# A change to a kernel

A Trainium2 kernel in raw Bass. Each change is traced through the code before it is run; then its result is given, and at the end why.

## The inputs

From the reference program:

~~~python
kernel_name = 'mk_adaln_d1_jaxref_r8_08b360'
_drawn_inputs = setup_inputs
def setup_inputs(seed: int=0):
    np.random.seed(seed)
    _w = jnp.asarray
    def _L0_attn_setup():
        import jax, jax.numpy as jnp
        import numpy as np
        B, S, HID = (2, 256, 256)
        NH, NKV, HD = (16, 4, 128)
        KV_DIM = NKV * HD
        key = jax.random.key(seed)
        ks = jax.random.split(key, 7)
        sc = 0.02
        return {'hidden_states': jax.random.normal(ks[0], (B, S, HID), dtype=jnp.float32), 'Wq': jax.random.normal(ks[1], (NH * HD, HID), dtype=jnp.float32) * sc, 'Wk': jax.random.normal(ks[2], (KV_DIM, HID), dtype=jnp.float32) * sc, 'Wv': jax.random.normal(ks[3], (KV_DIM, HID), dtype=jnp.float32) * sc, 'Wo': jax.random.normal(ks[4], (HID, NH * HD), dtype=jnp.float32) * sc, 'bo': jnp.zeros((HID,), dtype=jnp.float32)}
    _L0_attn_in = _L0_attn_setup()
    def _L0_ffn_setup():
        import jax, jax.numpy as jnp
        import numpy as np
        HIDDEN = 256
        INTER = 688
        LUT_SIZE = 16
        def _ghost_linear(x, idx, lut):
            w = lut[idx]
            return jnp.einsum('bsh,oh->bso', x, w)
        key = jax.random.key(seed)
        k_x, k_lut, k_g, k_u, k_d = jax.random.split(key, 5)
        x = jax.random.normal(k_x, (2, 512, HIDDEN), dtype=jnp.float32)
        lut = jax.random.normal(k_lut, (LUT_SIZE,), dtype=jnp.float32) * 0.02
        gate_idx = jax.random.randint(k_g, (INTER, HIDDEN), 0, LUT_SIZE, dtype=jnp.int32)
        up_idx = jax.random.randint(k_u, (INTER, HIDDEN), 0, LUT_SIZE, dtype=jnp.int32)
        down_idx = jax.random.randint(k_d, (HIDDEN, INTER), 0, LUT_SIZE, dtype=jnp.int32)
        return {'x': x, 'lut': lut, 'gate_idx': gate_idx, 'up_idx': up_idx, 'down_idx': down_idx}
    _L0_ffn_in = _L0_ffn_setup()
    _L0_c = _w((lambda *s: np.random.randn(*s).astype(np.float32) * 0.05)(4, 256))
    _L0_wmod = _w((lambda *s: np.random.randn(*s).astype(np.float32) * 0.05)(256, 6 * 256) * 256 ** (-0.5))
    _d = {'L0_attn_hidden_states': _L0_attn_in['hidden_states'], 'L0_attn_Wq': _L0_attn_in['Wq'], 'L0_attn_Wk': _L0_attn_in['Wk'], 'L0_attn_Wv': _L0_attn_in['Wv'], 'L0_attn_Wo': _L0_attn_in['Wo'], 'L0_attn_bo': _L0_attn_in['bo'], 'L0_ffn_lut': _L0_ffn_in['lut'], 'L0_ffn_gate_idx': _L0_ffn_in['gate_idx'], 'L0_ffn_up_idx': _L0_ffn_in['up_idx'], 'L0_ffn_down_idx': _L0_ffn_in['down_idx'], 'L0_c': _L0_c, 'L0_wmod': _L0_wmod}
    _x0 = _d['L0_attn_hidden_states']
    _d['L0_attn_hidden_states'] = jax.random.normal(jax.random.fold_in(jax.random.key(seed), 1), (4, 512, 256), dtype=_x0.dtype)
    del _x0
    return _d
def setup_inputs(seed=0):
    import zlib
    import numpy as np
    out = dict(_drawn_inputs(seed))
    spreads = {'L0_attn_bo': (0.0, 0.331)}
    factors = {'L0_attn_Wq': 4.878,
     'L0_attn_Wk': 4.669,
     'L0_attn_Wv': 3.856,
     'L0_attn_Wo': 3.871,
     'L0_ffn_lut': 5.442}
    for name, (base, spread) in spreads.items():
        noise = np.random.default_rng([zlib.crc32(name.encode()), seed]).standard_normal(out[name].shape)
        drawn = base * np.exp(spread * noise) if base else spread * noise
        out[name] = jnp.asarray(drawn.astype(out[name].dtype))
    for name, factor in factors.items():
        out[name] = (out[name] * factor).astype(out[name].dtype)
    return out
~~~

## The kernel

This version passes the check below. Parts that the changes do not touch are left out, as marked.

~~~python
from contextlib import ExitStack
import concourse.bass as bass
from concourse import mybir
F32 = mybir.dt.float32
F16 = mybir.dt.float16
I32 = mybir.dt.int32
ALU = mybir.AluOpType
ACT = mybir.ActivationFunctionType
AX = mybir.AxisListType
P = 128
NB, S, HID = 4, 512, 256
NG, NR, HD = 4, 4, 128
NT = S // P
NC = HID // P
NQ = NG * NR * HD
INTER = 688
FT = -(-INTER // P)
LAST_F = INTER - (FT - 1) * P
LUT = 16
STEPS = NG * NT
EPS = 1e-5
NEG = -3e38
SC = 64.0
GUARD = 0.25
TILE_OF = [3, 0, 2, 1]
OFF = [sum(TILE_OF[m] + 1 for m in range(r)) for r in range(NT)]
KT = sum(t + 1 for t in range(NT))
LAG_PV, LAG_O = 2, 3
PRING = 4
PTRING = 4
RING = 4
CHUNKS = [("k", 0), ("q", 0), ("v", 0), ("q", 1), ("o", 0), ("q", 2), ("o", 1), ("q", 3), ("o", 2), ("o", 3)]
CHUNKS_EARLY = 4
CHUNK_SLOTS = {1: [4], 2: [5], 4: [6], 5: [7], 7: [8], 8: [9]}
CH = NC * 512
HALF = INTER // 2
PIECES = ([("gate", c, h * HALF, HALF, P) for h in range(2) for c in range(NC)]
          + [("up", c, h * HALF, HALF, P) for h in range(2) for c in range(NC)]
          + [("down", f, 0, HID, P if f < FT - 1 else LAST_F) for f in range(FT)])
ON_DVE = [("bit0", 1), ("choose01", 0), ("choose23", 0), ("choose02", 0), ("choose45", 0), ("choose67", 0),
          ("bit1", 1), ("choose46", 0), ("bit2", 1), ("choose04", 0)]
ON_ACT = [(f"pair{k}", 0) for k in range(LUT // 2)] + [("bit3", 0), ("high", -1)]
ACT_LEAD = 5
MASK_BIT = {"choose01": 1, "choose23": 1, "choose45": 1, "choose67": 1, "choose02": 2, "choose46": 2, "choose04": 3}
def in_order(ops, ahead):
    return [(len(ops) * n + k - ahead, op, n + d) for n in range(-1, len(PIECES) + 1) for k, (op, d) in enumerate(ops)
            if 0 <= n + d < len(PIECES)]
DVE_LOOKUPS, ACT_LOOKUPS = in_order(ON_DVE, 0), in_order(ON_ACT, ACT_LEAD)
LOOKUP_BEGIN = min(DVE_LOOKUPS[0][0], ACT_LOOKUPS[0][0])
LOOKUP_END = max(DVE_LOOKUPS[-1][0], ACT_LOOKUPS[-1][0]) + 1
LOOKUP_SLOT = 1
def lookups(ops, s, n):
    quarters, q = NR * (STEPS - LOOKUP_SLOT), NR * (s - LOOKUP_SLOT) + n
    return [o for o in ops if (o[0] - LOOKUP_BEGIN) * quarters // (LOOKUP_END - LOOKUP_BEGIN) == q]
def done(ops, name, piece):
    return [o[1:] for o in ops].index((name, piece)) + 1
LN2_SLOT = 3
LN1_SLOT = 9
def gu_items(w):
    items = [("gu", w, 0, 0)]
    for n in range(1, FT):
        items += [("gu", w, n, 0), ("hh", w, n - 1, 0)]
    return items + [("hh", w, FT - 1, 0)]
def q_items(w, g):
    return [("k", w, g, 0)] + [("q", w, g, h) for h in range(NR)]
def fillers(first, last):
    f = [[] for _ in range(STEPS)]
    def put(slots, items):
        for n, it in enumerate(items):
            f[slots[n * len(slots) // len(items)]].append(it)
    put([0, 1, 2, 3], q_items(0, 1))
    put([4, 5, 6, 7], q_items(0, 2))
    put([5, 6, 7], [("v", 0, 1, t) for t in range(NT)])
    put([8, 9, 10], q_items(0, 3))
    if first:
        put([0, 1], [("mod", 0, 1, 0)] + [("row", 0, b, 0) for b in range(NB)])
        put([1], [("v", 0, 0, t) for t in range(NT)])
    else:
        put([5], [("h2", -1, c, 0) for c in range(NC)])
        put([6, 7, 8, 9, 10], gu_items(-1))
# ... lines 81 to 85 left out
    for s in range(STEPS):
        if not first or s >= LAG_O:
            f[s].append(("o", 0 if s >= LAG_O else -1, (s - LAG_O) % STEPS, 0))
    return f
PROLOGUE = [("mod", 0, 0, 0)] + [("h1", 0, c, 0) for c in range(NC)] + q_items(0, 0)
TAIL = [("h2", 0, c, 0) for c in range(NC)] + gu_items(0) + [("dn", 0, i, 0) for i in range(NT)]
def banks_of(kind):
    return {"gu": 2, "hh": 0}.get(kind, 1)
def share(items, n):
    return [it for k, it in enumerate(items) if -(-(k + 1) * NR // len(items)) - 1 == n]
def back(b, s, k, first):
    if s - k >= STEPS or (first and s < k):
        return None
    return (b, s - k) if s >= k else (b - 1, s - k + STEPS)
def to_transpose(b, s, n, first):
    old = back(b, s, LAG_PV, first)
    return (*old, n) if old and n <= TILE_OF[old[1] % NT] else None
def to_multiply(b, s, n, first):
    return to_transpose(b, s, n - 2, first) if n >= 2 else to_transpose(b, s - 1, n + 2, first) if s else (
        None if first else to_transpose(b - 1, STEPS - 1, n + 2, False))
def to_collect(b, s, n, first):
    for k, at in ((LAG_PV, n), (LAG_PV + 1, n + NR)):
        old = back(b, s, k, first)
        if old and at == TILE_OF[old[1] % NT] + 3:
            return old
    return None
def in_batch(s, j):
    return (s // NT) * KT + OFF[s % NT] + j
def key_tile(b, s, j):
    return b * (NG * KT) + in_batch(s, j)
def block_program(nc, x, wqT, wkT, wvT, woT, bo, lut, gate_iT, up_iT, down_iT, cT, wmod, out):
    with ExitStack() as ctx:
        def sb(name, shape, dt):
            return ctx.enter_context(nc.sbuf_tensor(name, shape, dt))
        def ps(name):
            return ctx.enter_context(nc.psum_tensor(name, [P, 512], F32))
        def sem(name):
            return ctx.enter_context(nc.semaphore(name))
# ... lines 124 to 127 left out
        wffn = {"gate": sb("wg", [P, 2, NC, INTER], F16), "up": sb("wu", [P, 2, NC, INTER], F16),
                "down": sb("wd", [P, 2, FT, HID], F16)}
# ... lines 130 to 165 left out
        half_o = outb[:, :, :].rearrange("p a n -> p (a n)")[:, 0:HALF]
        slot_of = [spare[0:2]] + [[spare[k + 1]] * 2 for k in range(1, 4)] + [spare[5:7], [spare[7]] * 2,
                                                                              [half_t[0]] * 2, [half_o] * 2]
        bits = [[m.bitcast(I32) for m in pair] for pair in (more, [half_t[1]] * 2, [half_x[0]] * 2, [half_x[1]] * 2)]
        lutb = sb("lutb", [P, LUT], F32)
        lutd = sb("lutd", [P, LUT // 2], F32)
        seven = sb("seven", [P, 1], F32)
        cin = sb("cin", [P, NC, NB], F32)
# ... lines 174 to 178 left out
        pt_ps = [ps("pt0"), ps("pt1")]
        ot_ps = [ps("ot0"), ps("ot1")]
        gen = [ps(f"gen{n}") for n in range(RING)]
        ident_set, mask_set, half_set, ident_0, mask_0 = (sem(n) for n in
                                                          ("ident_set", "mask_set", "half_set", "ident_0", "mask_0"))
        c_in, wm1_in, wm_in, lut_in, bo_in = (sem(n) for n in ("c_in", "wm1_in", "wm_in", "lut_in", "bo_in"))
        x_in, x1_in = sem("x_in"), sem("x1_in")
        early_in = [sem(f"early_in{n}") for n in range(CHUNKS_EARLY)]
        stage_in = [sem("stage_in0"), sem("stage_in1")]
        idx_in = [sem("idx_in0"), sem("idx_in1")]
        out_sent = [sem("out_sent0"), sem("out_sent1")]
        c_tanh, c_twice, c_silu, c_rep, mod_mm, mod_out = (sem(n) for n in
                                                           ("c_tanh", "c_twice", "c_silu", "c_rep", "mod_mm", "mod_out"))
        row_mm, row_sgn, row_out = sem("row_mm"), sem("row_sgn"), sem("row_out")
        w_hi, w_lo = sem("w_hi"), sem("w_lo")
        lut_table, lut_dve, lut_act, lut_low, seven_set = (sem(n) for n in
                                                           ("lut_table", "lut_dve", "lut_act", "lut_low", "seven_set"))
        sc_mm, sc_max, sc_exp, p_rs, p_inv, p_norm = (sem(n) for n in
                                                      ("sc_mm", "sc_max", "sc_exp", "p_rs", "p_inv", "p_norm"))
        pt_mm, pt_hi, pt_lo, pv_mm = sem("pt_mm"), sem("pt_hi"), sem("pt_lo"), sem("pv_mm")
        ot_hi, ot_lo, o_mm, o_add = sem("ot_hi"), sem("ot_lo"), sem("o_mm"), sem("o_add")
        q_mm, q_hi, q_lo = sem("q_mm"), sem("q_hi"), sem("q_lo")
        k_mm, k_hi, k_lo = sem("k_mm"), sem("k_hi"), sem("k_lo")
        v_mm, v_hi, v_lo = sem("v_mm"), sem("v_hi"), sem("v_lo")
        ln_stat = [sem("ln1_stat"), sem("ln2_stat")]
        ln_mv = [sem("ln1_mv"), sem("ln2_mv")]
        ln_eps = [sem("ln1_eps"), sem("ln2_eps")]
        ln_rstd = [sem("ln1_rstd"), sem("ln2_rstd")]
        ln_nmr = [sem("ln1_nmr"), sem("ln2_nmr")]
        ln_xn = [sem("ln1_xn"), sem("ln2_xn")]
        h_mm = [sem("h1_mm"), sem("h2_mm")]
        h_f = [sem("h1_f"), sem("h2_f")]
# ... lines 211 to 217 left out
        def chunk_view(kind, g, part):
            if kind == "o":
                return wo[:, part, g * NR:(g + 1) * NR, :]
            return {"q": wq, "k": wk, "v": wv}[kind][:, part, :, g * 512:(g + 1) * 512]
        def chunk_at(n):
            if n < CHUNKS_EARLY:
                return early[:, n * CH:(n + 1) * CH], early_in[n], 16
            m = n - CHUNKS_EARLY
            return stage[:, m % 2, :], stage_in[m % 2], 16 * (m // 2 + 1)
        def chunk_stage(kind, n):
            return chunk_at(n)[0].rearrange("p (a n) -> p a n", a=NR if kind == "o" else NC)
        def batches(eng, slots, tail):
            slots(0, True, False)
            with eng.Fori(1, NB - 1) as b:
                slots(b, False, False)
            slots(NB - 1, False, True)
            tail()
        @block.sync
        def _(sp):
            def load_chunk(n):
# ... lines 238 to 241 left out
                if kind == "o":
                    src = woT[g * NR * HD:(g + 1) * NR * HD, :].rearrange("(h d) n -> d h n", d=HD)
                    dst = dst.rearrange("p (h n) -> p h n", h=NR)
                else:
                    w = {"q": wqT, "k": wkT, "v": wvT}[kind]
                    src = w[:, g * 512:(g + 1) * 512].rearrange("(c p) n -> p c n", p=P)
                    dst = dst.rearrange("p (c n) -> p c n", c=NC)
                sp.dma_start(dst, src).then_inc(there, 16)
            def load_piece(n):
                kind, t, c0, cn, rows = PIECES[n]
                if n >= 2:
                    sp.wait_ge(lut_dve, done(DVE_LOOKUPS, "bit2", n - 2))
                    sp.wait_ge(lut_act, done(ACT_LOOKUPS, "bit3", n - 2))
                src = {"gate": gate_iT, "up": up_iT, "down": down_iT}[kind]
                sp.dma_start(idx[0:rows, n % 2, 0:cn], src[t * P:t * P + rows, c0:c0 + cn]).then_inc(idx_in[n % 2], 16)
            def load_x(b):
                sp.dma_start(xn[0][:, :, :], x[b].rearrange("(t p) n -> p t n", p=P)).then_inc(x_in, 16)
            def store(b, i):
                sp.wait_ge(dn_out, NT * b + i + 1)
                sp.dma_start(out[b, i * P:(i + 1) * P, :], outb[:, i % 2, :]).then_inc(out_sent[i % 2], 16)
# ... lines 262 to 270 left out
            sp.dma_start(bo_row[:, :], bo.rearrange("(o n) -> o n", o=1).broadcast_to([P, HID])).then_inc(bo_in, 16)
            sp.dma_start(lutb[:, :], lut.rearrange("(o n) -> o n", o=1).broadcast_to([P, LUT])).then_inc(lut_in, 16)
            def slots(b, first, last):
                if not last:
# ... lines 275 to 294 left out
            def tail():
                for i in range(NT):
                    store(NB - 1, i)
                for r in range(2):
                    sp.wait_ge(out_sent[r], 16 * NB * NT // 2)
            batches(sp, slots, tail)
        @block.tensor
        def _(pe):
# ... lines 303 to 305 left out
            def bank(sem_read, count):
                n = turn[0] % RING
                if users[n] is not None:
                    pe.wait_ge(*users[n])
                users[n] = (sem_read, count)
                turn[0] += 1
                return gen[n]
            def split_product(dst, pairs, done):
                last = None
                for n, (w, m) in enumerate(pairs):
                    for k, (a, c) in enumerate(((0, 0), (0, 1), (1, 0))):
                        last = pe.matmul(dst, w(a), m(c), start=(n == 0 and k == 0),
                                         stop=(n == len(pairs) - 1 and k == 2))
                last.then_inc(done, 1)
            def scores(b, s, n):
                g, i = s // NT, TILE_OF[s % NT]
                head = NR * (STEPS * b + s) + n
                pe.wait_ge(q_lo, NR * (NG * b + g) + n + 1)
                if n == 0:
                    pe.wait_ge(k_lo, NG * b + g + 1)
                split_product(bank(sc_max, head + 1)[:, 0:(i + 1) * P],
                              [(lambda a: qT[:, g % 2, a, n, i * P:(i + 1) * P],
                                lambda c: kT[:, g % 2, c, 0:(i + 1) * P])], sc_mm)
            def transposes(b, s, j):
                kt = key_tile(b, s, j)
                if j == 0:
                    pe.wait_ge(p_norm, STEPS * b + s + 1)
                ring = in_batch(s, j) % 2
                if not (isinstance(b, int) and kt < 2):
                    pe.wait_ge(pt_lo, kt - 1)
                for n in range(NR):
                    t = pe.transpose(pt_ps[ring][:, n * P:(n + 1) * P],
                                     prob[:, s % PRING, n, j * P:(j + 1) * P], ident[:, :])
                t.then_inc(pt_mm, 1)
            def values(b, s, j):
                g, i = s // NT, TILE_OF[s % NT]
                step = STEPS * b + s
                pe.wait_ge(pt_lo, key_tile(b, s, j) + 1)
                pe.wait_ge(v_lo, 2 * NT * b + NT * (g // 2) + j + 1)
                if j == 0 and not (isinstance(b, int) and step < 2):
                    pe.wait_ge(ot_lo, step - 1)
                ring = in_batch(s, j) % PTRING
                for k, (a, c) in enumerate(((0, 0), (0, 1), (1, 0))):
                    mm = pe.matmul(ot_ps[s % 2][:, :], vS[:, g // 2, a, j, (g % 2) * HD:(g % 2 + 1) * HD],
                                   pT[:, ring, c, :], start=(j == 0 and k == 0), stop=(j == i and k == 2))
                mm.then_inc(pv_mm, 1)
            def out_projection(b, s):
                step, g = STEPS * b + s, s // NT
                pe.wait_ge(ot_lo, step + 1)
                if isinstance(b, int) and b == 0:
                    pe.wait_ge(w_lo, CHUNKS.index(("o", g)) + 1)
                split_product(bank(o_add, step + 1)[:, 0:HID],
                              [(lambda a, n=n: oT[:, s % 2, a, n, :], lambda c, n=n: wo[:, c, g * NR + n, :])
                               for n in range(NR)], o_mm)
            def filler(kind, b, u, v):
                if kind == "o":
                    out_projection(b, u)
                elif kind == "mod":
                    dst = bank(mod_out, 2 * u + 2)
                    pe.wait_ge(wm_in if u else wm1_in, 16)
                    pe.wait_ge(c_silu, 1)
                    for m in range(2):
# ... lines 368 to 384 left out
                elif kind in ("h1", "h2"):
                    which = int(kind == "h2")
                    pe.wait_ge(ln_xn[which], NT * (b + 1))
                    dst = bank(h_f[which], NC * b + u + 1)
# ... lines 389 to 391 left out
                elif kind in ("q", "k"):
                    pe.wait_ge(h_lo[0], NC * (b + 1))
                    if kind == "q":
                        if isinstance(b, int) and b == 0:
                            pe.wait_ge(w_lo, CHUNKS.index(("q", u)) + 1)
                        w, col, lo, count, done = wq, (u * NR + v) * HD, q_lo, NR * (NG * b + u) + v + 1, q_mm
                    else:
                        if isinstance(b, int) and b == 0:
                            pe.wait_ge(w_lo, CHUNKS.index(("k", 0)) + 1)
                        w, col, lo, count, done = wk, u * HD, k_lo, NG * b + u + 1, k_mm
                    split_product(bank(lo, count)[:, :],
                                  [(lambda a, c=c: w[:, a, c, col:col + HD], lambda m, c=c: hT[0][:, m, c, :])
                                   for c in range(NC)], done)
                elif kind == "v":
                    if isinstance(b, int) and b == 0:
                        pe.wait_ge(w_lo, CHUNKS.index(("v", 0)) + 1)
                    pe.wait_ge(h_lo[0], NC * (b + 1))
                    split_product(bank(v_lo, 2 * NT * b + NT * u + v + 1)[:, 0:2 * HD],
                                  [(lambda a, c=c: hT[0][:, a, c, v * P:(v + 1) * P],
                                    lambda m, c=c: wv[:, m, c, u * 2 * HD:(u + 1) * 2 * HD])
                                   for c in range(NC)], v_mm)
                elif kind == "gu":
                    rows = P if u < FT - 1 else LAST_F
                    pe.wait_ge(h_lo[1], NC * (b + 1))
                    pe.wait_ge(lut_low, len(PIECES))
                    for name, read in (("gate", gu_gate), ("up", gu_hid)):
                        dst = bank(read, FT * b + u + 1)
                        w = wffn[name]
                        split_product(dst[0:rows, :],
                                      [(lambda a, c=c: w[:, a, c, u * P:u * P + rows],
                                        lambda m, c=c: hT[1][:, m, c, :]) for c in range(NC)], gu_mm)
                elif kind == "dn":
                    pe.wait_ge(hid_lo, FT * (b + 1))
                    rows = [P if f < FT - 1 else LAST_F for f in range(FT)]
                    split_product(bank(dn_gate, NT * b + u + 1)[:, 0:HID],
                                  [(lambda a, f=f: hidT[0:rows[f], a, f, u * P:(u + 1) * P],
                                    lambda m, f=f: wffn["down"][0:rows[f], m, f, :]) for f in range(FT)], dn_mm)
            pe.wait_ge(ident_set, 1)
            for kind, db, u, v in PROLOGUE:
                filler(kind, db, u, v)
            def attend(b, s, n, first):
                new, old = to_transpose(b, s, n, first), to_multiply(b, s, n, first)
                if new:
                    transposes(*new)
                if old:
                    values(*old)
# ... lines 438 to 453 left out
            def tail():
                for s in range(STEPS, STEPS + LAG_O):
                    for n in range(NR):
                        attend(NB - 1, s, n, False)
                    out_projection(NB - 1, s - LAG_O)
                for kind, _, u, v in TAIL:
                    filler(kind, NB - 1, u, v)
            batches(pe, slots, tail)
        @block.scalar
        def _(act):
            def high(dst, src, ready, count, done, scale=1.0):
                act.wait_ge(ready, count)
                act.activation(dst, src, ACT.Copy, scale=scale).then_inc(done, 1)
            def split_weight(n):
                kind, g = CHUNKS[n]
                dst = chunk_view(kind, g, 0)
                act.wait_ge(*chunk_at(n)[1:])
                act.activation(dst, chunk_stage(kind, n), ACT.Copy, scale=SC).then_inc(w_hi, 1)
            def lookup(op, n):
                kind, t, c0, cn, rows = PIECES[n]
                if op == "high":
                    act.wait_ge(lut_dve, done(DVE_LOOKUPS, "choose04", n))
                    act.activation(wffn[kind][0:rows, 0, t, c0:c0 + cn], slot_of[0][n % 2][0:rows, 0:cn],
                                   ACT.Copy).then_inc(lut_act, 1)
                    return
                freed = {"pair1": "choose01", "pair2": "choose02", "pair3": "choose02", "pair5": "choose45",
                         "pair6": "choose46", "pair7": "choose67", "bit3": "choose04"}
                if n and op in freed:
                    act.wait_ge(lut_dve, done(DVE_LOOKUPS, freed[op], n - 1))
                if n >= 2 and op == "pair4":
                    act.wait_ge(lut_dve, done(DVE_LOOKUPS, "choose04", n - 2))
                if op == "bit3":
                    act.activation(bits[3][0][0:rows, 0:cn], idx[0:rows, n % 2, 0:cn], ACT.Relu,
                                   bias=seven[0:rows, :]).then_inc(lut_act, 1)
                    return
                k = int(op[-1])
                if k == 0:
                    act.wait_ge(lut_dve, done(DVE_LOOKUPS, "bit0", n))
                    if n >= 2:
                        act.wait_ge(lut_low, n - 1)
                act.activation(slot_of[k][n % 2][0:rows, 0:cn], bits[0][n % 2][0:rows, 0:cn], ACT.Identity,
                               bias=lutb[0:rows, 2 * k:2 * k + 1], scale=lutd[0:rows, k:k + 1]).then_inc(lut_act, 1)
            def normalise(which, b, i):
                if i == 0:
                    act.wait_ge(ln_nmr[which], b + 1)
                src = xn[0] if which == 0 else x1
                act.activation(xn[which][:, i, :], src[:, i, :], ACT.Identity, bias=nmr[:, which, i:i + 1],
                               scale=rstd[:, which, i:i + 1]).then_inc(ln_xn[which], 1)
            def filler(kind, b, u, v, turn):
                if kind in ("h1", "h2"):
                    which = int(kind == "h2")
                    act.wait_ge(h_mm[which], NC * b + u + 1)
                    if u == 0 and isinstance(b, int) and b == 0 or which == 1:
                        act.wait_ge(mod_out, 2 * which + 2)
                    if which == 1:
                        act.wait_ge(row_out, NB)
                    act.activation(hf[:, which, u, :], gen[turn][:, :], ACT.Identity,
                                   bias=modT[:, 2 * which, u, bass.ds(b, 1)],
                                   scale=modT[:, 2 * which + 1, u, bass.ds(b, 1)]).then_inc(h_f[which], 1)
                    act.wait_ge(h_f[which], NC * b + u + 1)
                    act.activation(hT[which][:, 0, u, :], hf[:, which, u, :], ACT.Copy).then_inc(h_hi[which], 1)
                elif kind == "q":
                    high(qT[:, u % 2, 0, v, :], gen[turn][:, :], q_mm, NR * (NG * b + u) + v + 1, q_hi, 1 / SC)
                elif kind == "k":
                    high(kT[:, u % 2, 0, :], gen[turn][:, :], k_mm, NG * b + u + 1, k_hi, 1 / SC)
                elif kind == "v":
                    high(vS[:, u, 0, v, :], gen[turn][:, 0:2 * HD], v_mm, 2 * NT * b + NT * u + v + 1, v_hi, 1 / SC)
                elif kind == "gu":
                    rows = P if u < FT - 1 else LAST_F
                    n = FT * b + u
                    act.wait_ge(gu_mm, 2 * n + 2)
                    if u >= 2:
                        act.wait_ge(hid_lo, n - 1)
                    act.activation(act_t[0:rows, u % 2, :], gen[turn][0:rows, :], ACT.Tanh,
                                   scale=0.5 / SC).then_inc(gu_tanh, 1)
                elif kind == "hh":
                    rows = P if u < FT - 1 else LAST_F
                    high(hidT[0:rows, 0, u, :], act_t[0:rows, u % 2, :], gu_hid, FT * b + u + 1, hid_hi)
            act.wait_ge(seven_set, 1)
            act.wait_ge(c_in, 16)
            act.activation(cth[:, :, :], cin[:, :, :], ACT.Tanh, scale=0.5).then_inc(c_tanh, 1)
# ... lines 535 to 544 left out
            def high_probs(b, s, j):
                kt = key_tile(b, s, j)
                ring = in_batch(s, j) % PTRING
                if not (isinstance(b, int) and kt < PTRING):
                    act.wait_ge(pv_mm, kt - PTRING + 1)
                high(pT[:, ring, 0, :], pt_ps[ring % 2][:, :], pt_mm, kt + 1, pt_hi, SC)
            def exponent(b, s, n):
                head = NR * (STEPS * b + s) + n
                keys = (TILE_OF[s % NT] + 1) * P
                act.wait_ge(sc_max, head + 1)
                p = prob[:, s % PRING, n, 0:keys]
                act.activation(p, p, ACT.Exp, bias=nmax[:, s % PRING, n:n + 1], scale=-1.0,
                               accum_out=rsum[:, s % PRING, n:n + 1]).then_inc(sc_exp, 1)
            def high_out(b, s):
                step = STEPS * b + s
                if not (isinstance(b, int) and step < 2):
                    act.wait_ge(o_mm, step - 1)
                high(oT[:, s % 2, 0, :, :], ot_ps[s % 2][:, :].rearrange("p (h n) -> p h n", h=NR),
                     pv_mm, key_tile(b, s, TILE_OF[s % NT]) + 1, ot_hi, 1 / SC)
            def attend(b, s, n, first):
                done, new = to_collect(b, s, n, first), to_transpose(b, s, n, first)
                if done:
                    high_out(*done)
                if new:
                    high_probs(*new)
            def slots(b, first, last):
                fill = fillers(first, last)
                for s in range(STEPS):
# ... lines 573 to 575 left out
                    for n in range(NR):
# ... lines 577 to 586 left out
                        if first:
                            for _, op, m in lookups(ACT_LOOKUPS, s, n):
                                lookup(op, m)
            def tail():
                for s in range(STEPS, STEPS + LAG_O):
                    for n in range(NR):
                        attend(NB - 1, s, n, False)
                    turn[0] += 1
                for i in range(NT):
                    normalise(1, NB - 1, i)
                for kind, _, u, v in TAIL:
                    filler(kind, NB - 1, u, v, turn[0] % RING)
                    turn[0] += banks_of(kind)
            batches(act, slots, tail)
        @block.vector
        def _(dve):
            def hold():
                dve.nop(nofuse=True)
            def low(dst, src, hi, ready, count, done, scale):
                dve.wait_ge(ready, count)
                dve.scalar_tensor_tensor(out=dst, in0=src, scalar=scale, in1=hi,
                                         op0=ALU.mult, op1=ALU.subtract).then_inc(done, 1)
            def split_weight(n):
                kind, g = CHUNKS[n]
                low(chunk_view(kind, g, 1), chunk_stage(kind, n), chunk_view(kind, g, 0), w_hi, n + 1, w_lo, SC)
            def lookup(op, n):
                kind, t, c0, cn, rows = PIECES[n]
                if op.startswith("bit"):
                    k = int(op[-1])
                    if k == 0:
                        dve.wait_ge(idx_in[n % 2], 16 * (n // 2 + 1))
                        if n >= 2:
                            dve.wait_ge(lut_act, done(ACT_LOOKUPS, "pair7", n - 2))
                    elif n:
                        dve.wait_ge(lut_dve, done(DVE_LOOKUPS, {1: "choose67", 2: "choose46"}[k], n - 1))
                    dve.tensor_scalar(bits[k][n % 2][0:rows, 0:cn], idx[0:rows, n % 2, 0:cn], 1 << k, None,
                                      ALU.bitwise_and).then_inc(lut_dve, 1)
                    return
                x, y = int(op[-2]), int(op[-1])
                made = {"choose01": "pair1", "choose23": "pair3", "choose45": "pair5", "choose67": "pair7",
                        "choose04": "bit3"}
                chosen = {"choose01": "bit1", "choose02": "choose23", "choose46": "choose67", "choose04": "choose46"}
                if op in made:
                    dve.wait_ge(lut_act, done(ACT_LOOKUPS, made[op], n))
                if op in chosen:
                    dve.wait_ge(lut_dve, done(DVE_LOOKUPS, chosen[op], n))
                dve.copy_predicated(slot_of[x][n % 2][0:rows, 0:cn], bits[MASK_BIT[op]][n % 2][0:rows, 0:cn],
                                    slot_of[y][n % 2][0:rows, 0:cn]).then_inc(lut_dve, 1)
            def statistics(which, b, i):
                src = xn[0] if which == 0 else x1
                if which == 0 and i == 0:
                    dve.wait_ge(x_in, 16 * (b + 1))
                dve.bn_stats(stats[:, which, i, :], src[:, i, :]).then_inc(ln_stat[which], 1)
                dve.wait_ge(ln_stat[which], NT * b + i + 1)
                hold()
                dve.bn_aggr(mv[:, which, i, :], stats[:, which, i, :]).then_inc(ln_mv[which], 1)
            def variance(which, b):
                dve.wait_ge(ln_mv[which], NT * (b + 1))
                dve.tensor_scalar(mv[:, which, :, 0], mv[:, which, :, 0], -1.0, None, ALU.mult)
                dve.tensor_scalar(mv[:, which, :, 1], mv[:, which, :, 1], EPS, None, ALU.add).then_inc(ln_eps[which], 1)
            def out_add(b, s, turn):
                g, i = s // NT, TILE_OF[s % NT]
                step = STEPS * b + s
                dve.wait_ge(o_mm, step + 1)
                if isinstance(b, int) and b == 0 and s == 0:
                    dve.wait_ge(bo_in, 16)
                if g:
                    dve.wait_ge(o_add, step - NT + 1)
                dve.scalar_tensor_tensor(out=acc[:, i, :], in0=gen[turn][:, 0:HID], scalar=1 / SC,
                                         in1=(acc[:, i, :] if g else bo_row[:, :]),
                                         op0=ALU.mult, op1=ALU.add).then_inc(o_add, 1)
                if g == NG - 1:
                    dve.wait_ge(o_add, step + 1)
                    dve.tensor_tensor(acc[:, i, :], acc[:, i, :], row(b, 0), ALU.mult).then_inc(x1_gate, 1)
                    dve.wait_ge(x1_gate, NT * b + s % NT + 1)
                    if s % NT == 0:
                        dve.wait_ge(x1_in, 16 * (b + 1))
                    dve.tensor_tensor(x1[:, i, :], x1[:, i, :], acc[:, i, :], ALU.add).then_inc(x1_sum, 1)
                    dve.wait_ge(x1_sum, NT * b + s % NT + 1)
                    dve.bn_stats(stats[:, 1, i, :], x1[:, i, :]).then_inc(ln_stat[1], 1)
# ... lines 667 to 669 left out
            def row(b, which):
                return grow[:, bass.ds(b, 1), which, :].rearrange("p o n -> p (o n)")
            def filler(kind, b, u, v, turn):
                if kind == "o":
                    out_add(b, u, turn)
                elif kind == "q":
                    low(qT[:, u % 2, 1, v, :], gen[turn][:, :], qT[:, u % 2, 0, v, :],
                        q_hi, NR * (NG * b + u) + v + 1, q_lo, 1 / SC)
                elif kind == "k":
                    low(kT[:, u % 2, 1, :], gen[turn][:, :], kT[:, u % 2, 0, :], k_hi, NG * b + u + 1, k_lo, 1 / SC)
                elif kind == "v":
                    low(vS[:, u, 1, v, :], gen[turn][:, 0:2 * HD], vS[:, u, 0, v, :],
                        v_hi, 2 * NT * b + NT * u + v + 1, v_lo, 1 / SC)
                elif kind == "mod":
                    dve.wait_ge(mod_mm, u + 1)
                    md = gen[turn][:, 0:2 * NC * NB].rearrange("p (m n) -> p m n", m=2)
                    mt = modT[:, 2 * u:2 * u + 2, :, :].rearrange("p m c b -> p m (c b)")
                    dve.tensor_copy(mt[:, 0, :], md[:, 0, :]).then_inc(mod_out, 1)
                    dve.tensor_scalar(mt[:, 1, :], md[:, 1, :], 1.0, None, ALU.add).then_inc(mod_out, 1)
                elif kind == "row":
                    dve.wait_ge(row_mm, u + 1)
                    sgn, mag = hf[:, 1, 0, :], hf[:, 1, 1, :]
                    dve.tensor_scalar(sgn, gen[turn][:, :], 0.0, 2.0, ALU.is_ge, ALU.mult).then_inc(row_sgn, 1)
                    dve.wait_ge(row_sgn, 4 * u + 1)
                    dve.scalar_tensor_tensor(out=mag, in0=sgn, scalar=-1.0, in1=gen[turn][:, :],
                                             op0=ALU.add, op1=ALU.mult).then_inc(row_sgn, 1)
                    dve.wait_ge(row_sgn, 4 * u + 2)
                    dve.tensor_scalar(mag, mag, GUARD, None, ALU.max).then_inc(row_sgn, 1)
                    dve.wait_ge(row_sgn, 4 * u + 3)
                    dve.scalar_tensor_tensor(out=grow[:, u, :, :].rearrange("p a n -> p (a n)"), in0=sgn, scalar=-1.0,
                                             in1=mag, op0=ALU.add, op1=ALU.mult).then_inc(row_sgn, 1)
                    dve.wait_ge(row_sgn, 4 * u + 4)
                    dve.tensor_scalar(grow[:, u, 1, :], grow[:, u, 1, :], 1 / SC, None, ALU.mult).then_inc(row_out, 1)
                elif kind == "gu":
                    rows = P if u < FT - 1 else LAST_F
                    n = FT * b + u
                    t = act_t[0:rows, u % 2, :]
                    dve.wait_ge(gu_tanh, n + 1)
                    dve.scalar_tensor_tensor(out=t, in0=t, scalar=1.0, in1=gen[turn][0:rows, :],
                                             op0=ALU.add, op1=ALU.mult).then_inc(gu_gate, 1)
                    dve.wait_ge(gu_gate, n + 1)
                    dve.scalar_tensor_tensor(out=t, in0=t, scalar=0.5 / (SC * SC), in1=gen[(turn + 1) % RING][0:rows, :],
                                             op0=ALU.mult, op1=ALU.mult).then_inc(gu_hid, 1)
                elif kind == "dn":
                    n = NT * b + u
                    dve.wait_ge(dn_mm, n + 1)
                    if u >= 2:
                        dve.wait_ge(out_sent[u % 2], 32 * b + 16 * (u // 2))
                    dve.tensor_tensor(outb[:, u % 2, :], gen[turn][:, 0:HID], row(b, 1), ALU.mult).then_inc(dn_gate, 1)
                    dve.wait_ge(dn_gate, n + 1)
                    dve.tensor_tensor(outb[:, u % 2, :], outb[:, u % 2, :], x1[:, u, :], ALU.add).then_inc(dn_out, 1)
            dve.wait_ge(c_tanh, 1)
            dve.scalar_tensor_tensor(out=cth[:, :, :], in0=cth[:, :, :], scalar=1.0, in1=cin[:, :, :],
                                     op0=ALU.add, op1=ALU.mult).then_inc(c_twice, 1)
            dve.wait_ge(c_twice, 1)
            dve.tensor_scalar(csl[:, :, :], cth[:, :, :], 0.5, None, ALU.mult).then_inc(c_silu, 1)
            dve.wait_ge(c_silu, 1)
            for i in range(NT):
# ... lines 728 to 740 left out
            dve.wait_ge(lut_in, 16)
            dve.tensor_scalar(lutb[:, :], lutb[:, :], SC, None, ALU.mult).then_inc(lut_table, 1)
            dve.wait_ge(lut_table, 1)
            dve.tensor_tensor(lutd[:, :], pairs[:, :, 1], pairs[:, :, 0], ALU.subtract).then_inc(lut_table, 1)
            dve.wait_ge(lut_table, 2)
            def low_probs(b, s, j):
                ring = in_batch(s, j) % PTRING
                low(pT[:, ring, 1, :], pt_ps[ring % 2][:, :], pT[:, ring, 0, :], pt_hi, key_tile(b, s, j) + 1, pt_lo, SC)
# ... lines 749 to 763 left out
            def inverse(b, s):
                step = STEPS * b + s
                dve.wait_ge(sc_exp, NR * (step + 1))
                if not (isinstance(b, int) and step < PRING):
                    dve.wait_ge(p_norm, step - PRING + 1)
                dve.reciprocal(rinv[:, s % PRING, :], rsum[:, s % PRING, :]).then_inc(p_inv, 1)
            def low_out(b, s):
                low(oT[:, s % 2, 1, :, :], ot_ps[s % 2][:, :].rearrange("p (h n) -> p h n", h=NR), oT[:, s % 2, 0, :, :],
                    ot_hi, STEPS * b + s + 1, ot_lo, 1 / SC)
            def attend(b, s, n, first):
                done, new = to_collect(b, s, n, first), to_transpose(b, s, n, first)
                if done:
                    low_out(*done)
                if new:
                    low_probs(*new)
            def slots(b, first, last):
                fill = fillers(first, last)
                for s in range(STEPS):
# ... lines 782 to 784 left out
                    for n in range(NR):
# ... lines 786 to 793 left out
                        if first:
                            for _, op, m in lookups(DVE_LOOKUPS, s, n):
                                lookup(op, m)
                    if s == LN2_SLOT and not first:
                        variance(1, b - 1)
# ... lines 799 to 802 left out
            def tail():
                inverse(NB - 1, STEPS - 1)
                for s in range(STEPS, STEPS + LAG_O):
                    for n in range(NR):
                        attend(NB - 1, s, n, False)
                    out_add(NB - 1, s - LAG_O, turn[0] % RING)
                    turn[0] += 1
                variance(1, NB - 1)
                for kind, _, u, v in TAIL:
                    filler(kind, NB - 1, u, v, turn[0] % RING)
                    turn[0] += banks_of(kind)
            batches(dve, slots, tail)
        @block.gpsimd
        def _(pool):
            pool.memset(ident[:, :], 0.0).then_inc(ident_0, 1)
            pool.wait_ge(ident_0, 1)
            pool.affine_select(out=ident[:, :], in_=ident[:, :], compare_op=ALU.not_equal, fill=1.0, base=0,
                               pattern=[[-1, P]], channel_multiplier=1).then_inc(ident_set, 1)
            pool.memset(seven[:, :], -7.0).then_inc(seven_set, 1)
            pool.memset(mhalf[:, :], -0.5).then_inc(half_set, 1)
            pool.wait_ge(half_set, 1)
            def root(which, b):
                pool.wait_ge(ln_eps[which], b + 1)
                if not (isinstance(b, int) and b == 0):
                    pool.wait_ge(ln_xn[which], NT * b)
                pool.tensor_tensor(rstd[:, which, :], mv[:, which, :, 1], mhalf[:, :], ALU.pow).then_inc(ln_rstd[which], 1)
                pool.wait_ge(ln_rstd[which], b + 1)
                pool.tensor_tensor(nmr[:, which, :], mv[:, which, :, 0], rstd[:, which, :], ALU.mult).then_inc(ln_nmr[which], 1)
            def filler(kind, b, u, v):
                if kind in ("h1", "h2"):
                    which = int(kind == "h2")
                    pool.wait_ge(h_hi[which], NC * b + u + 1)
                    pool.tensor_tensor(hT[which][:, 1, u, :], hf[:, which, u, :], hT[which][:, 0, u, :],
                                       ALU.subtract).then_inc(h_lo[which], 1)
                elif kind == "hh":
                    rows = P if u < FT - 1 else LAST_F
                    pool.wait_ge(hid_hi, FT * b + u + 1)
                    pool.tensor_tensor(hidT[0:rows, 1, u, :], act_t[0:rows, u % 2, :], hidT[0:rows, 0, u, :],
                                       ALU.subtract).then_inc(hid_lo, 1)
            def divide(b, s):
                keys = (TILE_OF[s % NT] + 1) * P
                pool.wait_ge(p_inv, STEPS * b + s + 1)
                p = prob[:, s % PRING, :, 0:keys]
                pool.tensor_tensor(p, p, rinv[:, s % PRING, :].unsqueeze(2).broadcast_to([P, NR, keys]),
                                   ALU.mult).then_inc(p_norm, 1)
            def lookup_low(n):
                kind, t, c0, cn, rows = PIECES[n]
                pool.wait_ge(lut_act, done(ACT_LOOKUPS, "high", n))
                w = wffn[kind]
                pool.tensor_tensor(w[0:rows, 1, t, c0:c0 + cn], slot_of[0][n % 2][0:rows, 0:cn],
                                   w[0:rows, 0, t, c0:c0 + cn], ALU.subtract).then_inc(lut_low, 1)
            root(0, 0)
            pool.memset(mask[:, :], 0.0).then_inc(mask_0, 1)
            pool.wait_ge(mask_0, 1)
            pool.affine_select(out=mask[:, S - P:S], in_=mask[:, S - P:S], compare_op=ALU.is_ge, fill=NEG, base=0,
                               pattern=[[-1, P]], channel_multiplier=1).then_inc(mask_set, 1)
            for kind, db, u, v in PROLOGUE:
                filler(kind, db, u, v)
            def slots(b, first, last):
                fill = fillers(first, last)
                for s in range(STEPS):
                    if not (first and s == 0):
                        divide(*((b, s - 1) if s else (b - 1, STEPS - 1)))
                    for n in range(NR):
                        for kind, db, u, v in share(fill[s], n):
                            filler(kind, b + db, u, v)
                        if first:
                            for _, op, m in lookups(ACT_LOOKUPS, s, n):
                                if op == "high":
                                    lookup_low(m)
                    if s == LN2_SLOT and not first:
                        root(1, b - 1)
                    if s == LN1_SLOT and not last:
                        root(0, b + 1)
            def tail():
                divide(NB - 1, STEPS - 1)
                root(1, NB - 1)
                for kind, _, u, v in TAIL:
                    filler(kind, NB - 1, u, v)
            batches(pool, slots, tail)
_INS = [("x", "L0_attn_hidden_states"), ("wqT", "L0_attn_Wq"), ("wkT", "L0_attn_Wk"), ("wvT", "L0_attn_Wv"),
        ("woT", "L0_attn_Wo"), ("bo", "L0_attn_bo"), ("lut", "L0_ffn_lut"), ("gate_iT", "L0_ffn_gate_idx"),
        ("up_iT", "L0_ffn_up_idx"), ("down_iT", "L0_ffn_down_idx"), ("cT", "L0_c"), ("wmod", "L0_wmod")]
def kernel(**inputs):
    import numpy as np
# ... lines 888 to 891 left out
    for short, name in _INS:
        a = np.asarray(inputs[name])
        a = np.ascontiguousarray(a.T if short.endswith("T") else a)
        arrays[short] = a
        args.append(nc.dram_tensor(short, a.shape, mybir.dt.from_np(a.dtype), kind="ExternalInput").ap())
    args.append(nc.dram_tensor("y", (NB, S, HID), F32, kind="ExternalOutput").ap())
    block_program(nc, *args)
    return run(nc, [arrays], core_ids=[0]).results[0]["y"]
~~~

## The check

Each version is built for the chip and then run in the instruction-level simulator with its race detector on. The run must end, and the outputs must be finite and agree with the reference within bounds. A version can fail by a data race, a semaphore race, a deadlock, NaN or inf, wrong values, a read of memory that it has not written, or a refusal by the build. The simulator fills memory that was never written with NaN and refuses most reads of bytes that still belong to an earlier tile.

## Change 1, to the kernel above

~~~diff
--- before.py
+++ after.py
@@ -37,17 +37,17 @@
 PIECES = ([("gate", c, h * HALF, HALF, P) for h in range(2) for c in range(NC)]
           + [("up", c, h * HALF, HALF, P) for h in range(2) for c in range(NC)]
           + [("down", f, 0, HID, P if f < FT - 1 else LAST_F) for f in range(FT)])
-ON_DVE = [("bit0", 1), ("choose01", 0), ("choose23", 0), ("choose02", 0), ("choose45", 0), ("choose67", 0),
-          ("bit1", 1), ("choose46", 0), ("bit2", 1), ("choose04", 0)]
-ON_ACT = [(f"pair{k}", 0) for k in range(LUT // 2)] + [("bit3", 0), ("high", -1)]
-ACT_LEAD = 5
+PERIOD = 10
+ON_DVE = [(-10, "bit0"), (-4, "bit1"), (-2, "bit2"), (0, "choose01"), (1, "choose23"), (2, "choose02"),
+          (4, "choose45"), (5, "choose67"), (7, "choose46"), (9, "choose04")]
+ON_ACT = [(-4, "pair1"), (-3, "pair2"), (-2, "pair3"), (0, "pair5"), (1, "pair6"), (2, "pair7"), (3, "bit3"),
+          (13, "high")]
+ON_POOL = [(-7, "pair0"), (-4, "pair4"), (15, "low")]
 MASK_BIT = {"choose01": 1, "choose23": 1, "choose45": 1, "choose67": 1, "choose02": 2, "choose46": 2, "choose04": 3}
-def in_order(ops, ahead):
-    return [(len(ops) * n + k - ahead, op, n + d) for n in range(-1, len(PIECES) + 1) for k, (op, d) in enumerate(ops)
-            if 0 <= n + d < len(PIECES)]
-DVE_LOOKUPS, ACT_LOOKUPS = in_order(ON_DVE, 0), in_order(ON_ACT, ACT_LEAD)
-LOOKUP_BEGIN = min(DVE_LOOKUPS[0][0], ACT_LOOKUPS[0][0])
-LOOKUP_END = max(DVE_LOOKUPS[-1][0], ACT_LOOKUPS[-1][0]) + 1
+def in_order(ops):
+    return sorted((PERIOD * n + at, op, n) for n in range(len(PIECES)) for at, op in ops)
+DVE_LOOKUPS, ACT_LOOKUPS, POOL_LOOKUPS = in_order(ON_DVE), in_order(ON_ACT), in_order(ON_POOL)
+LOOKUP_BEGIN, LOOKUP_END = DVE_LOOKUPS[0][0], POOL_LOOKUPS[-1][0] + 1
 LOOKUP_SLOT = 1
 def lookups(ops, s, n):
     quarters, q = NR * (STEPS - LOOKUP_SLOT), NR * (s - LOOKUP_SLOT) + n
@@ -191,8 +191,8 @@
                                                            ("c_tanh", "c_twice", "c_silu", "c_rep", "mod_mm", "mod_out"))
         row_mm, row_sgn, row_out = sem("row_mm"), sem("row_sgn"), sem("row_out")
         w_hi, w_lo = sem("w_hi"), sem("w_lo")
-        lut_table, lut_dve, lut_act, lut_low, seven_set = (sem(n) for n in
-                                                           ("lut_table", "lut_dve", "lut_act", "lut_low", "seven_set"))
+        lut_table, lut_dve, lut_act, lut_pool, seven_set = (sem(n) for n in
+                                                           ("lut_table", "lut_dve", "lut_act", "lut_pool", "seven_set"))
         sc_mm, sc_max, sc_exp, p_rs, p_inv, p_norm = (sem(n) for n in
                                                       ("sc_mm", "sc_max", "sc_exp", "p_rs", "p_inv", "p_norm"))
         pt_mm, pt_hi, pt_lo, pv_mm = sem("pt_mm"), sem("pt_hi"), sem("pt_lo"), sem("pv_mm")
@@ -413,7 +413,7 @@
                 elif kind == "gu":
                     rows = P if u < FT - 1 else LAST_F
                     pe.wait_ge(h_lo[1], NC * (b + 1))
-                    pe.wait_ge(lut_low, len(PIECES))
+                    pe.wait_ge(lut_pool, len(POOL_LOOKUPS))
                     for name, read in (("gate", gu_gate), ("up", gu_hid)):
                         dst = bank(read, FT * b + u + 1)
                         w = wffn[name]
@@ -478,19 +478,14 @@
                     return
                 freed = {"pair1": "choose01", "pair2": "choose02", "pair3": "choose02", "pair5": "choose45",
                          "pair6": "choose46", "pair7": "choose67", "bit3": "choose04"}
-                if n and op in freed:
+                if n:
                     act.wait_ge(lut_dve, done(DVE_LOOKUPS, freed[op], n - 1))
-                if n >= 2 and op == "pair4":
-                    act.wait_ge(lut_dve, done(DVE_LOOKUPS, "choose04", n - 2))
                 if op == "bit3":
                     act.activation(bits[3][0][0:rows, 0:cn], idx[0:rows, n % 2, 0:cn], ACT.Relu,
                                    bias=seven[0:rows, :]).then_inc(lut_act, 1)
                     return
                 k = int(op[-1])
-                if k == 0:
-                    act.wait_ge(lut_dve, done(DVE_LOOKUPS, "bit0", n))
-                    if n >= 2:
-                        act.wait_ge(lut_low, n - 1)
+                act.wait_ge(lut_dve, done(DVE_LOOKUPS, "bit0", n))
                 act.activation(slot_of[k][n % 2][0:rows, 0:cn], bits[0][n % 2][0:rows, 0:cn], ACT.Identity,
                                bias=lutb[0:rows, 2 * k:2 * k + 1], scale=lutd[0:rows, k:k + 1]).then_inc(lut_act, 1)
             def normalise(which, b, i):
@@ -617,6 +612,7 @@
                         dve.wait_ge(idx_in[n % 2], 16 * (n // 2 + 1))
                         if n >= 2:
                             dve.wait_ge(lut_act, done(ACT_LOOKUPS, "pair7", n - 2))
+                            dve.wait_ge(lut_pool, done(POOL_LOOKUPS, "pair4", n - 2))
                     elif n:
                         dve.wait_ge(lut_dve, done(DVE_LOOKUPS, {1: "choose67", 2: "choose46"}[k], n - 1))
                     dve.tensor_scalar(bits[k][n % 2][0:rows, 0:cn], idx[0:rows, n % 2, 0:cn], 1 << k, None,
@@ -628,6 +624,8 @@
                 chosen = {"choose01": "bit1", "choose02": "choose23", "choose46": "choose67", "choose04": "choose46"}
                 if op in made:
                     dve.wait_ge(lut_act, done(ACT_LOOKUPS, made[op], n))
+                if op in ("choose01", "choose45"):
+                    dve.wait_ge(lut_pool, done(POOL_LOOKUPS, f"pair{x}", n))
                 if op in chosen:
                     dve.wait_ge(lut_dve, done(DVE_LOOKUPS, chosen[op], n))
                 dve.copy_predicated(slot_of[x][n % 2][0:rows, 0:cn], bits[MASK_BIT[op]][n % 2][0:rows, 0:cn],
@@ -845,12 +843,24 @@
                 p = prob[:, s % PRING, :, 0:keys]
                 pool.tensor_tensor(p, p, rinv[:, s % PRING, :].unsqueeze(2).broadcast_to([P, NR, keys]),
                                    ALU.mult).then_inc(p_norm, 1)
-            def lookup_low(n):
+            def lookup(op, n):
                 kind, t, c0, cn, rows = PIECES[n]
-                pool.wait_ge(lut_act, done(ACT_LOOKUPS, "high", n))
-                w = wffn[kind]
-                pool.tensor_tensor(w[0:rows, 1, t, c0:c0 + cn], slot_of[0][n % 2][0:rows, 0:cn],
-                                   w[0:rows, 0, t, c0:c0 + cn], ALU.subtract).then_inc(lut_low, 1)
+                if op == "low":
+                    pool.wait_ge(lut_act, done(ACT_LOOKUPS, "high", n))
+                    w = wffn[kind]
+                    pool.tensor_tensor(w[0:rows, 1, t, c0:c0 + cn], slot_of[0][n % 2][0:rows, 0:cn],
+                                       w[0:rows, 0, t, c0:c0 + cn], ALU.subtract).then_inc(lut_pool, 1)
+                    return
+                k = int(op[-1])
+                pool.wait_ge(lut_dve, done(DVE_LOOKUPS, "bit0", n))
+                if n >= 2:
+                    if k == 0:
+                        pool.wait_ge(lut_pool, done(POOL_LOOKUPS, "low", n - 2))
+                    else:
+                        pool.wait_ge(lut_dve, done(DVE_LOOKUPS, "choose04", n - 2))
+                pool.tensor_scalar(slot_of[k][n % 2][0:rows, 0:cn], bits[0][n % 2][0:rows, 0:cn],
+                                   lutd[0:rows, k:k + 1], lutb[0:rows, 2 * k:2 * k + 1],
+                                   ALU.mult, ALU.add).then_inc(lut_pool, 1)
             root(0, 0)
             pool.memset(mask[:, :], 0.0).then_inc(mask_0, 1)
             pool.wait_ge(mask_0, 1)
@@ -867,9 +877,8 @@
                         for kind, db, u, v in share(fill[s], n):
                             filler(kind, b + db, u, v)
                         if first:
-                            for _, op, m in lookups(ACT_LOOKUPS, s, n):
-                                if op == "high":
-                                    lookup_low(m)
+                            for _, op, m in lookups(POOL_LOOKUPS, s, n):
+                                lookup(op, m)
                     if s == LN2_SLOT and not first:
                         root(1, b - 1)
                     if s == LN1_SLOT and not last:
~~~

### Trace

1. The diff in order.
 - Schedule tables: `in_order` is rebuilt with explicit positions and `PERIOD = 10`. `pair0` and `pair4` move from the scalar queue to a new `ON_POOL` list, and `low` joins that list.
 - `LOOKUP_BEGIN`/`LOOKUP_END` come from the new tables.
 - Semaphore `lut_low` is renamed `lut_pool`.
 - Tensor "gu": waits `lut_pool >= len(POOL_LOOKUPS)`.
 - Scalar `lookup`: the `pair0`/`pair4` waits go; every pair now waits for `bit0`.
 - Vector `lookup`: `bit0` gains a wait on `pair4` of n-2, and `choose01`/`choose45` gain waits on `pair0`/`pair4`.
 - GpSimd: `lookup_low` becomes `lookup`, with a `tensor_scalar` into `slot_of[0]` and `slot_of[4]`.
 - GpSimd `slots`: iterates `POOL_LOOKUPS`.

2. Vector order. In period n, positions 10n to 10n+9 hold `bit0`(n+1), `choose01`, `choose23`, `choose02`, `choose45`, `choose67`, `bit1`(n+1), `choose46`, `bit2`(n+1), `choose04`. The tie at 10n between `bit0`(n+1) and `choose01`(n) sorts by name, so `bit0` is first. That is the old sequence exactly. `done` still compares `o[1:]`, which is (op, piece), so its form fits the new tuples.

3. Scalar order. `pair5`, `pair6`, `pair7`, `bit3` of n stand at 10n to 10n+3. `high`(n-1) ties with `bit3`(n) at 10n+3 and follows it by name. `pair1`, `pair2`, `pair3` of n+1 stand at 10n+6 to 10n+8. Could dropping the `op in freed` test give a KeyError? The remaining operations past the `high` return are pairs 1, 2, 3, 5, 6, 7 and `bit3`, and all are keys of `freed`. Closed.

4. Does `bit3` still see a loaded `idx`? It follows `pair7`(n), which waits for `bit0`(n), and `bit0` waits on `idx_in[n % 2]`. The reload in `load_piece` waits for `bit2` and `bit3` of n-2. That closes the index buffer.

5. The GpSimd operands. `bits[0]` is an I32 view and `slot_of` lies in SBUF; `lutd` and `lutb` columns are F32 [P,1] scalars of one dtype, and GpSimd touches no PSUM here. Who wrote the tables first? The vector queue writes `lutb` and `lutd`, executes `dve.wait_ge(lut_table, 2)`, and only then reaches any `bit0`; GpSimd waits for `bit0`. The table reads are ordered.

6. Reuse of `bits[0]`. `bit0`(n) overwrites slot n%2, last read by all eight pairs of n-2. The scalar readers are covered by `pair7`, the last of them in its order. The GpSimd readers are covered by the new wait on `pair4`(n-2), whose count also includes `pair0`(n-2). The Trainium skill warns that consecutive GpSimd instructions are no barrier between the cores, but the counted wait needs all those increments to have arrived. Closed.

7. The GpSimd order. Positions are `pair0`(n) at 10n-7, `pair4`(n) at 10n-4, `low`(n) at 10n+15. Sorted from the start:
 - -7 `pair0`(0), count 1
 - -4 `pair4`(0), count 2
 - 3 `pair0`(1), count 3
 - 6 `pair4`(1), count 4
 - 13 `pair0`(2), count 5
 - 15 `low`(0), count 6
 - 16 `pair4`(2), count 7

 Pieces 0 and 1 skip the `if n >= 2` block, so the first four need only `bit0`.

8. Does the wait in `pair0`(2) look backwards? The line is `pool.wait_ge(lut_pool, done(POOL_LOOKUPS, "low", n - 2))`. For n=2 it asks for `low`(0), index 5, so `lut_pool >= 6`. Before this instruction the GpSimd queue has issued just four increments. The fifth belongs to the blocked `pair0`(2) itself, the sixth to `low`(0) behind it.

9. Could another queue supply the missing counts, or could `low`(0) be issued first? Both printed `.then_inc(lut_pool, 1)` lines are in this GpSimd `lookup`; the vector and tensor queues only wait on it. In `slots`, `lookups` filters the sorted list. The quarter of position 13 is 23 * 60 // 156 = 8, thus s=3, n=0; that of 15 is 25 * 60 // 156 = 9, thus s=3, n=1. With LOOKUP_END = 13 * 10 + 15 + 1 = 146 and LOOKUP_BEGIN = -10, 156 is the right span. `low`(0) lies one quarter later on the same in-order queue. The sequencer cannot get past the wait.

10. Is this only the first piece? For any n, `pair0`(n) at 10n-7 precedes `low`(n-2) at 10(n-2)+15 = 10n-5, so it recurs for a middle piece n=7 (63 against 65) and the last, n=13 (123 against 125). In the old code the scalar `pair0`(n) stood at 10n-5 and waited on another queue's `low`(n-2), whose `high`(n-2) stood at 10n-6. That order was satisfiable; the move placed waiter and supplier on one queue in the wrong order.

11. What the stall holds up. GpSimd stops at s=3, n=0 of batch 0, so later `divide` calls never increment `p_norm`, which `transposes` awaits. `choose01`(2) also waits for `pair0`(2), stopping the vector queue, and `gu` needs all 42 `lut_pool` counts.

12. Remaining places. `pair4`(n) waits for `choose04`(n-2) at 10n-11, earlier in the vector order. `low` waits for `high`(n) at 10n+13, which is consistent. The aliasing of `spare` and `more`, and the placing of `load_piece`, are in left-out lines (partly `slots`), so nothing is claimed there.

13. Weighing. Index reuse, table reads and mask reuse are covered by printed waits. The self-wait of `pair0`(2) on `lut_pool >= 6` with four increments done is certain on every schedule and involves no timing. The forecast is a deadlock in the first batch.

Verdict before the run: it deadlocks (chance of passing: 2 in 100).

### Result

The version deadlocked.

~~~text
DeadlockException: Deadlock detected!
simulate(): machine quiescent with 17 timeline(s) still parked — deadlock:
  Core 0: PL waits for an instruction of its own.
  The program has branches, so an instruction said to be still to come may never run.
  Core 0: PL is stuck at I-9637 (TensorScalarPtr, kernel.py:861): lut_pool (Sem136) is 4 and must be >= 6. PL I-9637 (TensorScalarPtr, kernel.py:861) would add 1, but PL is stuck at it; 37 more instructions would add to it.
  Core 0: DVE is stuck at I-7261 (EventSemaphore, just before kernel.py:631): lut_pool (Sem136) is 4 and must be
~~~

## Trying a fix

Step 8 found this: PL at kernel.py:861 is `pair0`(2), holding `lut_pool` at 4 against 6. DVE's line, cut short, follows from step 11. `low`(n-2) must precede `pair0`(n); moving `pair0` to -5 ties them, and the name sort puts `low` first, leaving `LOOKUP_END` unchanged.

~~~diff
--- before.py
+++ after.py
@@ -43,5 +43,5 @@
 ON_ACT = [(-4, "pair1"), (-3, "pair2"), (-2, "pair3"), (0, "pair5"), (1, "pair6"), (2, "pair7"), (3, "bit3"),
           (13, "high")]
-ON_POOL = [(-7, "pair0"), (-4, "pair4"), (15, "low")]
+ON_POOL = [(-5, "pair0"), (-4, "pair4"), (15, "low")]
 MASK_BIT = {"choose01": 1, "choose23": 1, "choose45": 1, "choose67": 1, "choose02": 2, "choose46": 2, "choose04": 3}
 def in_order(ops):
~~~

`low`(0) becomes the fifth GpSimd lookup and `pair0`(2) the sixth, so its wait becomes `lut_pool >= 5` with five increments ahead. Every printed lookup wait then points to an earlier place: `choose01` at 0 still follows `pair0` at -5, and `low` at 15 follows `high` at 13. The total stays 42. What remains is aliasing of `spare` in left-out lines, now written from GpSimd, which could show a race that the deadlock hid. Chance of passing: 83 in 100.

The patched version passed the check.

The run confirms that the new order ends with correct outputs and no reported race; the patched version was not run on a chip. It cures the fault: the wait stays and is now met. `pair0` gives up lead, five places before `choose01` instead of seven. For `pair0`(n) the awaited place is earlier only by the name sort: `low`(n-2) and `pair0`(n) both stand at 10n-5. Moving `low` to 13 would also order them; that was not run.

## Why change 1 failed

The rule comes from the code, and the Trainium skill's TensorE page calls the GpSimd queue strict FIFO: a queue cannot get past a wait that only an increment issued behind that wait on the same queue could meet. Before the change, `pair0` waited on the scalar queue while GpSimd, free to go on, issued `low`. The order of the two on one queue did not arise.

A chip would hang as well, by the code's own order; not run.

The trace in hindsight. The forecast was right. Step 8 decided it, step 9 shut off any other supplier, and step 10 showed that the order recurs at every n from 2. Those steps hold. Step 11's `choose01`(2) needs count 5, which fits DVE parked on `lut_pool` at 4; its required value is not in the message, so that pairing is likely. Step 12 left buffer aliasing and `load_piece` placement to left-out lines; the failing run does not settle them, and the patched version passed with those lines untouched.

To carry over. When work moves onto a queue that also issues the increments it waits for, write out that queue's sorted order, and check for every waiting piece that whatever part of the awaited count no other queue supplies is issued ahead of the waiter.
